# Rescheduling the first SAGE walk: sorting work split into new turn groups, bulk loads moved to the activation queue behind the first gathers, accumulator cleared earlier

A Trainium2 kernel in raw Bass, reviewed for correctness before it was run.

## The reference

~~~python
import numpy as np
import jax
import jax.numpy as jnp
def _softmax(x, axis=-1):
    return jax.nn.softmax(x, axis=axis)
def _gelu(x):
    return jax.nn.gelu(x, approximate=True)
def _silu(x):
    return jax.nn.silu(x)
def _sigmoid(x):
    return jax.nn.sigmoid(x)
def _layernorm(x, axis=-1, eps=1e-05):
    m = jnp.mean(x, axis=axis, keepdims=True)
    v = jnp.var(x, axis=axis, keepdims=True)
    return (x - m) / jnp.sqrt(v + eps)
def _scatter_add(tgt, idx, src, axis=0):
    return tgt.at[idx].add(src)
def _segment_sum(src, seg, n):
    return jax.ops.segment_sum(src, seg, n)
kernel_name = 'mk_gnn_resnorm_d4_gnn_r8_0bbd6f'
def setup_inputs(seed: int=0):
    np.random.seed(seed)
    _w = jnp.asarray
    def _rec_inputs():
        import jax
        import jax.numpy as jnp
        _gk = jax.random.key(seed)
        x = -0.0008691 + 1 * jax.random.normal(jax.random.fold_in(_gk, 1), (12500, 128), jnp.float32)
        src = jax.random.randint(jax.random.fold_in(_gk, 2), (200000,), 0, 12500, jnp.int32)
        dst = jax.random.randint(jax.random.fold_in(_gk, 3), (200000,), 0, 12500, jnp.int32)
        _o = jnp.argsort(dst, stable=True)
        src = src[_o]
        dst = dst[_o]
        return (x, src, dst)
    x, src, dst = _rec_inputs()
    def _L0_gnn_setup():
        import jax, jax.numpy as jnp
        import numpy as np
        N_NODES = 1250
        N_EDGES = 80000
        D = 128
        def _mean_aggregate(x, src, dst, num_nodes):
            msg = x[src]
            summed = jax.ops.segment_sum(msg, dst, num_segments=num_nodes)
            cnt = jax.ops.segment_sum(jnp.ones_like(dst, dtype=x.dtype), dst, num_segments=num_nodes)
            return summed / jnp.maximum(cnt, 1.0)[:, None]
        def _sage_conv(x, src, dst, W_l, b, W_r, num_nodes):
            aggr = _mean_aggregate(x, src, dst, num_nodes)
            return aggr @ W_l + b + x @ W_r
        key = jax.random.key(seed)
        ks = jax.random.split(key, 8)
        s = 1.0 / np.sqrt(D)
        return {'node_fts': jax.random.normal(ks[0], (N_NODES, D), dtype=jnp.float32), 'edge_index': jax.random.randint(ks[1], (2, N_EDGES), 0, N_NODES, dtype=jnp.int64), 'W1_l': jax.random.normal(ks[2], (D, D), dtype=jnp.float32) * s, 'b1': jnp.zeros((D,), dtype=jnp.float32), 'W1_r': jax.random.normal(ks[3], (D, D), dtype=jnp.float32) * s, 'W2_l': jax.random.normal(ks[4], (D, D), dtype=jnp.float32) * s, 'b2': jnp.zeros((D,), dtype=jnp.float32), 'W2_r': jax.random.normal(ks[5], (D, D), dtype=jnp.float32) * s}
    _L0_gnn_all = _L0_gnn_setup()
    _L0_gnn_in = {k: v for k, v in _L0_gnn_all.items() if k in ('W1_l', 'b1', 'W1_r', 'W2_l', 'b2', 'W2_r')}
    del _L0_gnn_all
    def _L1_gnn_setup():
        import jax, jax.numpy as jnp
        import numpy as np
        N, E, D = (12500, 80000, 128)
        BN_EPS = 1e-05
        def _batchnorm(h, gamma, beta):
            mean = jnp.mean(h, axis=0)
            var = jnp.var(h, axis=0)
            return gamma * (h - mean) * jax.lax.rsqrt(var + BN_EPS) + beta
        key = jax.random.key(seed)
        ks = jax.random.split(key, 8)
        x = jax.random.normal(ks[0], (N, D), dtype=jnp.float32)
        edge_index = jax.random.randint(ks[1], (2, E), 0, N, dtype=jnp.int64)
        s = 1.0 / np.sqrt(D)
        W1 = jax.random.uniform(ks[2], (D, D), jnp.float32, -s, s)
        b1 = jax.random.uniform(ks[3], (D,), jnp.float32, -s, s)
        W2 = jax.random.uniform(ks[4], (D, D), jnp.float32, -s, s)
        b2 = jax.random.uniform(ks[5], (D,), jnp.float32, -s, s)
        return {'x': x, 'edge_index': edge_index, 'eps': jnp.array([0.1], dtype=jnp.float32), 'W1': W1, 'b1': b1, 'g1': jnp.ones((D,), jnp.float32), 'beta1': jnp.zeros((D,), jnp.float32), 'W2': W2, 'b2': b2, 'g2': jnp.ones((D,), jnp.float32), 'beta2': jnp.zeros((D,), jnp.float32)}
    _L1_gnn_all = _L1_gnn_setup()
    _L1_gnn_in = {k: v for k, v in _L1_gnn_all.items() if k in ('eps', 'W1', 'b1', 'g1', 'beta1', 'W2', 'b2', 'g2', 'beta2')}
    del _L1_gnn_all
    def _L2_gnn_setup():
        import jax, jax.numpy as jnp
        import numpy as np
        N_NODES = 1250
        N_EDGES = 80000
        IN_CH = 128
        OUT_CH = 128
        key = jax.random.key(seed)
        k1, k2, k3, k4 = jax.random.split(key, 4)
        x = jax.random.normal(k1, (N_NODES, IN_CH), dtype=jnp.float32)
        edge_index = jax.random.randint(k2, (2, N_EDGES), 0, N_NODES, dtype=jnp.int64)
        bound = 1.0 / np.sqrt(2 * IN_CH)
        W = jax.random.uniform(k3, (OUT_CH, 2 * IN_CH), dtype=jnp.float32, minval=-bound, maxval=bound)
        b = jax.random.uniform(k4, (OUT_CH,), dtype=jnp.float32, minval=-bound, maxval=bound)
        return {'x': x, 'W': W, 'b': b, 'edge_index': edge_index}
    _L2_gnn_all = _L2_gnn_setup()
    _L2_gnn_in = {k: v for k, v in _L2_gnn_all.items() if k in ('W', 'b')}
    del _L2_gnn_all
    def _L3_gnn_setup():
        import jax, jax.numpy as jnp
        import numpy as np
        N, E, F_IN, F_OUT = (6250, 200000, 128, 128)
        ALPHA = 0.2
        key = jax.random.key(seed)
        k1, k2, k3, k4 = jax.random.split(key, 4)
        h = jax.random.normal(k1, (N, F_IN), dtype=jnp.float32)
        edge_index = jax.random.randint(k2, (2, E), 0, N, dtype=jnp.int32)
        gain = 1.414
        std_W = gain * np.sqrt(2.0 / (F_IN + F_OUT))
        std_a = gain * np.sqrt(2.0 / (1 + 2 * F_OUT))
        W = std_W * jax.random.normal(k3, (F_IN, F_OUT), dtype=jnp.float32)
        a = std_a * jax.random.normal(k4, (1, 2 * F_OUT), dtype=jnp.float32)
        return {'h': h, 'edge_index': edge_index, 'W': W, 'a': a}
    _L3_gnn_all = _L3_gnn_setup()
    _L3_gnn_in = {k: v for k, v in _L3_gnn_all.items() if k in ('W', 'a')}
    del _L3_gnn_all
    return {'x': x, 'src': src, 'dst': dst, 'L0_gnn_W1_l': _L0_gnn_in['W1_l'], 'L0_gnn_b1': _L0_gnn_in['b1'], 'L0_gnn_W1_r': _L0_gnn_in['W1_r'], 'L0_gnn_W2_l': _L0_gnn_in['W2_l'], 'L0_gnn_b2': _L0_gnn_in['b2'], 'L0_gnn_W2_r': _L0_gnn_in['W2_r'], 'L1_gnn_eps': _L1_gnn_in['eps'], 'L1_gnn_W1': _L1_gnn_in['W1'], 'L1_gnn_b1': _L1_gnn_in['b1'], 'L1_gnn_g1': _L1_gnn_in['g1'], 'L1_gnn_beta1': _L1_gnn_in['beta1'], 'L1_gnn_W2': _L1_gnn_in['W2'], 'L1_gnn_b2': _L1_gnn_in['b2'], 'L1_gnn_g2': _L1_gnn_in['g2'], 'L1_gnn_beta2': _L1_gnn_in['beta2'], 'L2_gnn_W': _L2_gnn_in['W'], 'L2_gnn_b': _L2_gnn_in['b'], 'L3_gnn_W': _L3_gnn_in['W'], 'L3_gnn_a': _L3_gnn_in['a']}
def reference(x, src, dst, L0_gnn_W1_l, L0_gnn_b1, L0_gnn_W1_r, L0_gnn_W2_l, L0_gnn_b2, L0_gnn_W2_r, L1_gnn_eps, L1_gnn_W1, L1_gnn_b1, L1_gnn_g1, L1_gnn_beta1, L1_gnn_W2, L1_gnn_b2, L1_gnn_g2, L1_gnn_beta2, L2_gnn_W, L2_gnn_b, L3_gnn_W, L3_gnn_a):
    import jax
    import jax.numpy as jnp
    def _L0_gnn_ref(node_fts, edge_index, W1_l, b1, W1_r, W2_l, b2, W2_r):
        import jax, jax.numpy as jnp
        import numpy as np
        N_NODES = 1250
        N_EDGES = 80000
        D = 128
        def _mean_aggregate(x, src, dst, num_nodes):
            msg = x[src]
            summed = jax.ops.segment_sum(msg, dst, num_segments=num_nodes)
            cnt = jax.ops.segment_sum(jnp.ones_like(dst, dtype=x.dtype), dst, num_segments=num_nodes)
            return summed / jnp.maximum(cnt, 1.0)[:, None]
        def _sage_conv(x, src, dst, W_l, b, W_r, num_nodes):
            aggr = _mean_aggregate(x, src, dst, num_nodes)
            return aggr @ W_l + b + x @ W_r
        src, dst = (edge_index[0], edge_index[1])
        n = node_fts.shape[0]
        x = jax.nn.relu(_sage_conv(node_fts, src, dst, W1_l, b1, W1_r, n))
        x = jax.nn.relu(_sage_conv(x, src, dst, W2_l, b2, W2_r, n))
        return x
    def _L1_gnn_ref(x, edge_index, eps, W1, b1, g1, beta1, W2, b2, g2, beta2):
        import jax, jax.numpy as jnp
        import numpy as np
        N, E, D = (12500, 80000, 128)
        BN_EPS = 1e-05
        def _batchnorm(h, gamma, beta):
            mean = jnp.mean(h, axis=0)
            var = jnp.var(h, axis=0)
            return gamma * (h - mean) * jax.lax.rsqrt(var + BN_EPS) + beta
        src, dst = (edge_index[0], edge_index[1])
        aggr = jax.ops.segment_sum(x[src], dst, num_segments=x.shape[0])
        h = (1.0 + eps) * x + aggr
        h = jax.nn.relu(_batchnorm(h @ W1.T + b1, g1, beta1))
        h = jax.nn.relu(_batchnorm(h @ W2.T + b2, g2, beta2))
        return h
    def _L2_gnn_ref(x, W, b, edge_index):
        import jax, jax.numpy as jnp
        import numpy as np
        N_NODES = 1250
        N_EDGES = 80000
        IN_CH = 128
        OUT_CH = 128
        src, dst = (edge_index[0], edge_index[1])
        x_i = x[dst]
        x_j = x[src]
        feat = jnp.concatenate([x_i, x_j - x_i], axis=-1)
        msg = feat @ W.T + b
        out = jax.ops.segment_max(msg, dst, num_segments=x.shape[0])
        return jnp.where(jnp.isfinite(out), out, 0.0)
    def _L3_gnn_ref(h, edge_index, W, a):
        import jax, jax.numpy as jnp
        import numpy as np
        N, E, F_IN, F_OUT = (6250, 200000, 128, 128)
        ALPHA = 0.2
        n = h.shape[0]
        row, col = (edge_index[0], edge_index[1])
        Wh = h @ W
        a_src, a_dst = (a[0, :F_OUT], a[0, F_OUT:])
        score = Wh[row] @ a_src + Wh[col] @ a_dst
        edge_e = jnp.exp(-jax.nn.leaky_relu(score, negative_slope=ALPHA))
        e_rowsum = jax.ops.segment_sum(edge_e, row, num_segments=n)
        h_prime = jax.ops.segment_sum(edge_e[:, None] * Wh[col], row, num_segments=n)
        h_prime = h_prime / e_rowsum[:, None]
        return jax.nn.elu(h_prime)
    edge_index = jnp.stack([src, dst])
    x = _layernorm(x + _L0_gnn_ref(x, edge_index, L0_gnn_W1_l, L0_gnn_b1, L0_gnn_W1_r, L0_gnn_W2_l, L0_gnn_b2, L0_gnn_W2_r), axis=-1)
    x = _layernorm(x + _L1_gnn_ref(x, edge_index, L1_gnn_eps, L1_gnn_W1, L1_gnn_b1, L1_gnn_g1, L1_gnn_beta1, L1_gnn_W2, L1_gnn_b2, L1_gnn_g2, L1_gnn_beta2), axis=-1)
    x = _layernorm(x + _L2_gnn_ref(x, L2_gnn_W, L2_gnn_b, edge_index), axis=-1)
    x = _layernorm(x + _L3_gnn_ref(x, edge_index, L3_gnn_W, L3_gnn_a), axis=-1)
    return x
_drawn_inputs = setup_inputs
def setup_inputs(seed=0):
    import zlib
    import numpy as np
    out = dict(_drawn_inputs(seed))
    spreads = {'L0_gnn_b1': (0.0, 0.1),
     'L0_gnn_b2': (0.0, 0.1),
     'L1_gnn_g1': (1.0, 0.2),
     'L1_gnn_beta1': (0.0, 0.1),
     'L1_gnn_g2': (1.0, 0.2),
     'L1_gnn_beta2': (0.0, 0.1)}
    factors = {}
    for name, (base, spread) in spreads.items():
        noise = np.random.default_rng([zlib.crc32(name.encode()), seed]).standard_normal(out[name].shape)
        drawn = base * np.exp(spread * noise) if base else spread * noise
        out[name] = jnp.asarray(drawn.astype(out[name].dtype))
    for name, factor in factors.items():
        out[name] = (out[name] * factor).astype(out[name].dtype)
    return out
~~~

## The kernel before

This version passed the check below.

Parts that the change does not touch are left out, as marked.

~~~python
import concourse.bass as bass
from concourse import mybir
from contextlib import ExitStack
P = 128
D = 128
N_NODES = 12500
N_EDGES = 200000
J = 8
CHUNK = P * J
CHUNKS = -(-N_EDGES // CHUNK)
EDGES = CHUNKS * CHUNK
COLS = CHUNKS * J
BLOCKS = -(-N_NODES // P)
NODES = BLOCKS * P
PAD_NODE = NODES - 1
STEPS = 3 * BLOCKS + 1
EMPTY = STEPS - (CHUNKS + BLOCKS - 1)
ACC_BLOCKS = BLOCKS + EMPTY
TURNS = CHUNKS - 1
RING = 4
LAPS = CHUNKS // RING
ROW = D + 2
G = 2
GROUPS = BLOCKS // G
W = G * P
LOT = 7
LOTS = BLOCKS // LOT
DST_SHIFT = 14
BLOCK_SHIFT = 7
BIG = 3.0e38
LN_EPS = 1e-5
BN_EPS = 1e-5
LRELU_SLOPE = 0.2
SAGE1, SAGE2, GIN, EDGE, GAT = range(5)
WALKS_BEFORE = {SAGE1: 0, SAGE2: 1, GIN: 2, GAT: 3}
SCATTER_AFTER = {SAGE1: 3, SAGE2: 13, GIN: 30, EDGE: 3}
COUNT_TURNS = -(-BLOCKS // 3)
RANK_TURNS = BLOCKS // 2
X_PARTS = LOTS // 2
CONSTS = 15 + X_PARTS
assert COUNT_TURNS + RANK_TURNS < BLOCKS and BLOCKS % 2 == 0
assert CHUNKS % RING == 0 and BLOCKS % G == 0 and GROUPS % 2 == 1 and EMPTY >= 0
assert NODES <= 1 << DST_SHIFT and 1 << BLOCK_SHIFT == P
class Tally:
    def __init__(self, engine, sem):
        self.engine, self.sem, self.n, self.offset = engine, sem, 0, 0
    def up(self, instruction):
        self.n += 1
        instruction.then_inc(self.sem, 1)
    def done(self):
        self.engine.wait_ge(self.sem, self.offset + self.n)
    def link(self, instruction):
        self.up(instruction)
        self.done()
    def enter(self, i, per):
        self.at, self.per, self.offset = self.n, per, i * per
    def leave(self, times):
        assert self.n - self.at == self.per, (self.n - self.at, self.per)
        self.n = self.at + self.per * times
        self.offset = 0
def gnn(nc, A, out):
    fp32, bf16, i32 = mybir.dt.float32, mybir.dt.bfloat16, mybir.dt.int32
    ALU, ACT = mybir.AluOpType, mybir.ActivationFunctionType
    ds = bass.ds
    with ExitStack() as ctx:
        def sb(name, shape, dt=fp32):
            return ctx.enter_context(nc.sbuf_tensor(name, shape, dt))
        def sem(name):
            return ctx.enter_context(nc.semaphore(name))
        def dram(name, shape, dt=fp32):
            return nc.dram_tensor(name, shape, dt, kind="Internal").ap()
# ... lines 72 to 83 left out
        X = sb("X", [P, BLOCKS, D])
        Y = sb("Y", [P, ACC_BLOCKS * D])
# ... lines 86 to 88 left out
        work = sb("work", [P, 2, J * P])
        idx_ring = sb("idx_ring", [P, RING, J], i32)
        pair_ring = sb("pair_ring", [P, RING, J], i32)
        wts = {n: sb("w_" + n, [P, D]) for n in ("l1", "r1", "l2", "r2", "g1", "g2")}
        w_edge = sb("w_edge", [P, 2 * D])
# ... lines 94 to 100 left out
        below = sb("below", [P, P])
        ones = sb("ones", [P, P])
        ones_bf = sb("ones_bf", [P, 1], bf16)
        part_i = sb("part_i", [P, 1], i32)
        iota_f = sb("iota_f", [P, STEPS])
        part_f = sb("part_f", [P, 1])
        first_node = sb("first_node", [P, ACC_BLOCKS])
        samp = sb("samp", [P, 2], i32)
        sampf = sb("sampf", [P, 2])
        srow = sb("srow", [1, CHUNKS], i32)
        chunk_at = sb("chunk_at", [1, 2, STEPS], i32)
        steps_to = sb("steps_to", [1, 2, CHUNKS], i32)
        count = sb("count", [P, 3 * COUNT_TURNS])
        offs = sb("offs", [P, BLOCKS])
        inv = sb("inv", [P, BLOCKS])
        deg = sb("deg", [P, BLOCKS])
        lone = sb("lone", [P, BLOCKS])
        last_i = sb("last_i", [P, BLOCKS], i32)
        pick_idx = sb("pick_idx", [P, 2, LOT], i32)
        mv = sb("mv", [P, BLOCKS, 2])
        rstd = sb("rstd", [P, BLOCKS])
        lmv = sb("lmv", [P, LOT, 2])
        lstat = sb("lstat", [P, LOT, 6])
        bn = sb("bn", [P, 2, 4])
        ps = ctx.enter_context(nc.psum_tensor("ps", [P, 8, 512], fp32))
# ... lines 126 to 128 left out
        acc_wh = acc_flat[:, 0:BLOCKS * ROW].rearrange("p (b r) -> p b r", r=ROW)
        iota_i = acc_flat[:, 0:STEPS].bitcast(i32)
        wts["at"] = Y[:, NODES:NODES + D]
        scan_b = mv[:, :, :].rearrange("p b t -> p (b t)")[:, 0:BLOCKS]
        hot = onehot[:, :, :, :].rearrange("p a j n -> p a (j n)")
        words = Y[:, 0:COLS].bitcast(i32)
        words_src = Y[:, COLS:2 * COLS].bitcast(i32)
        words_dst = (onehot[:, :, :, :].rearrange("p a j n -> p (a j n)")
                     [:, 3 * J * P - COLS:3 * J * P].bitcast(i32))
        work4 = work[:, :, :].rearrange("p a (q f) -> p a q f", f=P)
        fed_b = work4[:, :, 0:2 * G, :]
# ... lines 140 to 151 left out
        SORT = NODES - 4 * COLS
# ... lines 153 to 159 left out
        OWN_BANK, TURN_BANK, MIX_BANK, SIDE_BANK = 0, 3, 5, 7
        def by_chunk(v):
            return v.rearrange("(c p j) -> p c j", p=P, j=J)
        def as_chunks(v):
            return v.rearrange("p (c j) -> p c j", j=J)
        S = {n: sem(n) for n in """
# ... lines 166 to 187 left out
        def grouped(engine, body, first=None, last=None):
# ... lines 189 to 192 left out
            if last:
                last(GROUPS - 1, 0)
        def staged(engine, make, use, chain=None, per=0):
            make(0, 0)
            make(1, 1)
# ... lines 198 to 211 left out
        def _(sp):
            def load(dst, src, s):
                sp.dma_start(dst, src).then_inc(S[s], 16)
            def stage_idx(q, r, c):
                sp.dma_start(idx_ring[:, r, :], idx_src[q][:, ds(c, 1), :].rearrange("p o j -> p (o j)")
# ... lines 217 to 221 left out
            def announce(q, r, lap):
                sp.wait_ge(gathered[r], 16 * J * (q * LAPS + lap + 1))
                sp.sem_inc(S["chunks_here"], 1)
            def feed_gathers(q):
                with sp.Fori(0, LAPS - 1) as lap:
                    for r in range(RING):
                        announce(q, r, lap)
                        stage_idx(q, r, (lap + 1) * RING + r)
                for r in range(RING):
                    announce(q, r, LAPS - 1)
            def first_idx(q):
                for r in range(RING):
                    stage_idx(q, r, r)
            def feed_scatter(q):
# ... lines 236 to 240 left out
                        sp.wait_ge(scattered[r], 16 * J * (lap + 1))
                        settle(sp)
                        stage_place(r, (lap + 1) * RING + r)
                for r in range(RING):
                    sp.wait_ge(scattered[r], 16 * J * (lap0 + n))
            first_idx(SAGE1)
            dst = A["dst_before"][1:EDGES + 1]
            firsts = dst.rearrange("(c e) -> c e", e=CHUNK)
            with nc.allow_non_contiguous_dma(reason="one word per chunk"):
                load(samp[:, 0:1], firsts[1:P + 1, 0:1], "samples_loaded")
                load(samp[0:TURNS - P, 1:2], firsts[P + 1:CHUNKS, 0:1], "samples_loaded")
                load(srow[0:1, 0:TURNS], firsts[1:CHUNKS, 0:1].rearrange("c o -> o c"), "samples_loaded")
            load(as_chunks(raw_key), by_chunk(dst), "keys_loaded")
            load(as_chunks(raw_src), by_chunk(A["src"]), "src_loaded")
            load(raw_dst, dst.rearrange("(p t) -> p t", p=P), "marks_loaded")
            load(raw_prev, A["dst_before"][0:EDGES].rearrange("(p t) -> p t", p=P), "marks_loaded")
            for n, a in (("l1", "W1_l"), ("r1", "W1_r"), ("l2", "W2_l"), ("r2", "W2_r"),
                         ("g1", "gin_W1t"), ("g2", "gin_W2t"), ("at", "gat_Wt")):
                load(wts[n][:, :], A[a], "consts_loaded")
            load(w_edge[:, D:2 * D], A["edge_Wt"][0:P, :], "consts_loaded")
            load(w_edge[:, 0:D], A["edge_Wt"][P:2 * P, :], "consts_loaded")
            load(w_gat[:, 0:D], A["gat_W"], "consts_loaded")
            load(a_cols[:, :], A["gat_a"], "consts_loaded")
            load(vecs[:, :], A["vecs"], "consts_loaded")
            load(sage_bias[:, :, :], A["biases"][0:2, :].rearrange("(o r) f -> o r f", o=1), "consts_loaded")
            load(edge_bias[:, :], A["biases"][2:3, :], "consts_loaded")
            load(eps1[:, :], A["eps"].partition_broadcast(P), "consts_loaded")
            for i in range(X_PARTS):
                at = slice(i * 2 * LOT, (i + 1) * 2 * LOT)
                load(X[:, at, :], A["x"].rearrange("(b p) f -> p b f", p=P)[:, at, :], "consts_loaded")
            feed_gathers(SAGE1)
            sp.wait_ge(S["pair_out"], 16)
            sp.wait_ge(S["starts_out"], 16)
            sp.wait_ge(S["place_out"], 16)
            feed_scatter(SAGE1)
            first_idx(SAGE2)
            sp.wait_ge(stored["sage1"], 16 * GROUPS)
            load(Yn[:, :, :], h1_rows.rearrange("(b p) f -> p b f", p=P), "h1_loaded")
            feed_gathers(SAGE2)
            feed_scatter(SAGE2)
            first_idx(GIN)
            feed_gathers(GIN)
# ... lines 283 to 317 left out
            for r in range(RING):
                sp.wait_ge(row_stored[r], 16 * LAPS)
            feed_scatter(EDGE)
            sp.wait_ge(fed["gat"], 1)
# ... lines 322 to 351 left out
        def _(pool):
# ... lines 353 to 360 left out
            def gathers(q):
                for r in range(RING):
                    if q != GAT:
                        pool.wait_ge(idx_here[r], 16 * (q * LAPS + 1))
                    gather_chunk(q, r)
                if q != EDGE:
                    pool.wait_ge(S["src_tabled" if q == GAT else "tabled"], 2)
                with pool.Fori(1, LAPS) as lap:
                    for r in range(RING):
                        pool.wait_ge(idx_here[r], 16 * (q * LAPS + lap + int(q != GAT)))
                        if q == EDGE:
                            pool.wait_ge(row_stored[r], 16 * lap)
# ... lines 373 to 398 left out
            for r in range(RING):
                pool.wait_ge(row_stored[r], 16 * LAPS)
            with pool.Fori(0, LOTS // 2) as i:
                for half in range(2):
# ... lines 403 to 414 left out
        def _(pe):
# ... lines 416 to 423 left out
            def walk(q, between=None):
                side = int(q == GAT)
                base = WALKS_BEFORE[q] * STEPS
                def step(k, buf):
                    c = pe.value_load(chunk_at[0:1, side, ds(k, 1)], min_val=0, max_val=CHUNKS - 1)
                    pe.wait_ge(S["chunks_here"], c + (q * CHUNKS + 1))
                    if q == GAT:
                        pe.wait_ge(S["weights_ready"], k + 1)
                    else:
                        pe.wait_ge(S["onehot_ready"], k + (base + 1))
                    for j in range(J):
                        last = mm(ps[:, buf, 0:D + 1], onehot[:, buf, j, :],
                                  ring[:, ds((c & (RING - 1)) * J + j, 1), 0:D + 1]
                                  .rearrange("p o f -> p (o f)"),
                                  start=j == 0, stop=j == J - 1)
                    last.then_inc(S["steps_done"], 1)
                step(0, 0)
                parts = ((0, COUNT_TURNS), (COUNT_TURNS, BLOCKS - COUNT_TURNS)) if between else ((0, BLOCKS),)
                for start, turns in parts:
                    if start:
                        between()
                    with pe.Fori(0, turns) as i:
                        for n in (1, 2, 3):
                            step(3 * i + (3 * start + n), n % 3)
            def dense(n, turn_of, mix_of):
                def both(g, half):
                    turn_of(g, half)
                    mix_of(g - 1, 1 - half)
                def last(g, half):
                    if n in ("sage2", "gin1"):
# ... lines 454 to 508 left out
            def sum_counts():
                pe.wait_ge(S["consts_loaded"], 16 * CONSTS)
                mm(ps[:, SIDE_BANK - 1, 0:2], wts["at"][:, :], a_cols[:, :]).then_inc(S["wa_mm"], 1)
                pe.wait_ge(S["counted"], 1)
                mm(ps[:, SIDE_BANK, 0:BLOCKS], below[:, :], count[:, 0:BLOCKS])
                mm(ps[:, SIDE_BANK, P:P + BLOCKS], ones[:, :], count[:, 0:BLOCKS]).then_inc(S["counted_mm"], 1)
            walk(SAGE1, sum_counts)
            pe.wait_ge(S["degrees_ready"], 1)
# ... lines 517 to 531 left out
            def rows_turn(c, r):
                pe.wait_ge(S["chunks_here"], c + (EDGE * CHUNKS + 1))
                for j in range(J):
                    last = turn(ps[:, 2 * (r % 2) + j // 4, (j % 4) * P:(j % 4 + 1) * P],
# ... lines 536 to 566 left out
        def _(act):
            chain = Tally(act, S["act_chain"])
            roots = [0]
            def root():
                roots[0] += 1
                act.wait_ge(S["sqrt_in"], roots[0])
                what = bn[:, 0, 1:2] if roots[0] == 2 else bn[:, 1, 1:2] if roots[0] == 3 else rstd[:, :]
                nc.scalar.activation(what, what, ACT.Sqrt).then_inc(S["sqrt_out"], 1)
            def copy_turned(n, width):
                def f(g, half):
                    act.wait_ge(turned[n], g + 1)
                    nc.scalar.copy(turned_b[:, half, 0:width, :].rearrange("p q n -> p (q n)"),
                                   ps[:, TURN_BANK + half, 0:width * P]).then_inc(copied[n], 1)
                return f
            def dense(first, use):
                def both(g, half):
                    first(g, half)
                    use(g - 1, 1 - half)
                grouped(act, both, first=first, last=use)
            def store_group(n, rows, src, cols):
                act.dma_start(rows.rearrange("(g b p) f -> g p b f", p=P, b=G)[ds(cols, 1), :, :, :]
                              .rearrange("o p b f -> p (o b) f"), src).then_inc(stored[n], 16)
            def use_sage1(g, half):
                act.wait_ge(mixed["sage1"], g + 1)
                to = acc[:, ds(g * G, G), 0:D]
                nc.scalar.activation(to, ps[:, MIX_BANK + half, 0:W].rearrange("p (i f) -> p i f", i=G),
                                     ACT.Relu).then_inc(used["sage1"], 1)
                act.wait_ge(used["sage1"], g + 1)
                store_group("sage1", h1_rows, to, g)
            def send(to, frm, ready, sent):
                act.wait_ge(S[ready], 1)
                act.dma_start(to, frm).then_inc(S[sent], 16)
            send(by_chunk(pair_dram), as_chunks(raw_key), "pair_ready", "pair_out")
            send(starts_dram.rearrange("(p t) -> p t", p=P),
                 Y[:, COLS:COLS + COLS // 2].bitcast(bf16), "starts_ready", "starts_out")
            send(by_chunk(place_dram), as_chunks(place_i.bitcast(i32)), "place_ready", "place_out")
            dense(copy_turned("sage1", 2 * G), use_sage1)
            grouped(act, copy_turned("sage2", 2 * G))
            root()
            with act.Fori(0, LOTS) as m:
                act.wait_ge(S["normed"], m + 1)
                act.dma_start(x1_rows.rearrange("(m b p) f -> m p b f", b=LOT, p=P)[ds(m, 1), :, :, :]
                              .rearrange("o p b f -> p (o b) f"),
                              X[:, ds(m * LOT, LOT), :]).then_inc(S["x1_out"], 16)
            grouped(act, copy_turned("gin1", G))
            root()
            def normed_relu(n, layer):
                def f(g, half):
                    act.wait_ge(used[n], g + 1)
                    nc.scalar.activation(turned_b[:, half, 0:G, :].rearrange("p q n -> p (q n)"),
                                         Y[:, ds(g * W, W)], ACT.Relu, bias=bn[:, layer, 3:4],
                                         scale=bn[:, layer, 2:3]).then_inc(copied[n], 1)
                return f
            act.wait_ge(S["gin_ready"], 1)
            grouped(act, normed_relu("gin2", 0))
            root()
            act.wait_ge(S["gin_ready"], 2)
            grouped(act, normed_relu("gin3", 1))
            root()
            def use_edge(g, half):
                act.wait_ge(mixed["edge"], g + 1)
                to = acc[:, ds(g * G, G), 0:D]
                frm = ps[:, MIX_BANK + half, :].rearrange("p (i f) -> p i f", i=G)
                chain.link(nc.scalar.copy(to, frm[:, :, 0:D]))
                store_group("edge", z_rows, to, g)
            def looped_dense(first, use, per):
                first(0, 0)
                with act.Fori(0, (GROUPS - 1) // 2) as i:
# ... lines 635 to 641 left out
            def rows_copy(c, r):
                act.wait_ge(S["rows_turned"], c + 1)
                nc.scalar.copy(rowsT[:, r % 2, :].rearrange("f (p j) -> f j p", j=J),
                               ps[:, 2 * (r % 2):2 * (r % 2) + 2, :].rearrange("f a (j p) -> f (a j) p", p=P)
                               ).then_inc(S["rows_copied"], 1)
            def back_copy(c, r):
                act.wait_ge(S["back_turned"], c + 1)
                a = 4 + 2 * (r % 2)
                nc.scalar.copy(ring[:, r * J:(r + 1) * J, 0:D],
# ... lines 651 to 662 left out
            def use_gat(g, half):
                act.wait_ge(mixed["gat"], g + 1)
                frm = ps[:, MIX_BANK + half, :].rearrange("p (i f) -> p i f", i=G)
                nc.scalar.copy(inv[:, ds(g * G, G)], frm[:, :, D]).then_inc(used["gat"], 1)
                chain.up(nc.scalar.copy(acc_wh[:, ds(g * G, G), 0:D], frm[:, :, 0:D]))
                chain.link(nc.scalar.copy(acc_wh[:, ds(g * G, G), D + 1:D + 2], frm[:, :, D + 1:D + 2]))
                store_group("gat", wh_rows, acc_wh[:, ds(g * G, G), :], g)
            looped_dense(copy_turned("gat", G), use_gat, 2)
            def weigh(k, n):
                act.wait_ge(S["scores_ready"], k + 1)
                chain.link(nc.scalar.activation(score[:, n % 3, :], score[:, n % 3, :], ACT.Exp, scale=-1.0))
                for j in range(J):
# ... lines 675 to 683 left out
            with act.Fori(0, LOTS // 2) as i:
                chain.enter(i, 2)
                for n in range(2):
                    act.wait_ge(S["h_ready"], 2 * i + n + 1)
                    chain.link(nc.scalar.activation(e_lot[n], h_lot[n], ACT.Relu, scale=-1.0))
                    nc.scalar.activation(e_lot[n], e_lot[n], ACT.Exp, scale=-1.0).then_inc(S["e_ready"], 1)
# ... lines 690 to 692 left out
        def _(dve):
# ... lines 694 to 699 left out
            def path_tables(side, mask, tabled, mm_done):
# ... lines 701 to 713 left out
                up(v.scalar_tensor_tensor(out=sampf[:, 0:1], in0=samp[:, 0:1], scalar=0.0, in1=part_f[:, :],
                                          op0=ALU.add, op1=ALU.add))
                up(v.scalar_tensor_tensor(out=sampf[0:TURNS - P, 1:2], in0=samp[0:TURNS - P, 1:2],
                                          scalar=float(P), in1=part_f[0:TURNS - P, :], op0=ALU.add, op1=ALU.add))
                link(v.scalar_tensor_tensor(out=steps_to[:, side, 0:TURNS], in0=srow[:, 0:TURNS], scalar=1.0,
                                            in1=iota_f[0:1, 0:TURNS], op0=ALU.add, op1=ALU.add))
                up(v.tensor_scalar(before[:, 0, :], iota_f[:, :], sampf[:, 0:1], None, ALU.is_gt))
                v.tensor_scalar(before[0:TURNS - P, 1, :], iota_f[0:TURNS - P, :], sampf[0:TURNS - P, 1:2],
# ... lines 722 to 729 left out
            def one_hot(side, k, buf, c=None):
                c = chunk_of(side, k) if c is None else c
                return c, v.scalar_tensor_tensor(
                    out=onehot[:, buf, :, :], in0=wide(key[:, ds(c * J, J)], P),
                    scalar=first_node[:, ds(block_of(k, c), 1)],
                    in1=iota_f[:, 0:P].unsqueeze(1).to_broadcast([P, J, P]), op0=ALU.subtract, op1=ALU.is_equal)
            def add_step(q, k, buf, c=None):
                base = WALKS_BEFORE[q] * STEPS
                c = chunk_of(int(q == GAT), k) if c is None else c
                to = acc[:, ds(block_of(k, c), 1), :].rearrange("p o f -> p (o f)")
                dve.wait_ge(S["acc_done"], k + (base + WALKS_BEFORE[q] + 1))
                dve.wait_ge(S["steps_done"], k + (base + 1))
                v.tensor_tensor(to, to, ps[:, buf, 0:D + 1], ALU.add).then_inc(S["acc_done"], 1)
            def clear_acc():
                v.memset(acc[:, :, :], 0.0).then_inc(S["acc_done"], 1)
            def walk(q, parts=((BLOCKS, 1, None, 0),), between=None):
                clear_acc()
                _, ins = one_hot(0, 0, 0)
                ins.then_inc(S["onehot_ready"], 1)
                start = 0
                for turns, triples, hook, per in parts:
                    if start:
                        between(start)
                    with dve.Fori(0, turns) as i:
                        chain.enter(i, per)
                        c = chunk_of(0, 3 * triples * i + 3 * start)
                        for n in range(1, 3 * triples + 1):
                            k = 3 * triples * i + (3 * start + n)
                            c_next, ins = one_hot(0, k, n % 3)
                            ins.then_inc(S["onehot_ready"], 1)
                            add_step(q, k - 1, (n - 1) % 3, c)
                            c = c_next
                        if hook:
                            hook(i)
                        chain.leave(turns)
                    start += turns * triples
                assert start == BLOCKS
                add_step(q, STEPS - 1, (STEPS - 1) % 3)
                dve.wait_ge(S["acc_done"], (WALKS_BEFORE[q] + 1) * (STEPS + 1))
            def walk_gat():
                def step(k, n, c, c_next_at, c_before=None):
                    buf = n % 3
                    _, ins = one_hot(1, k, buf, c)
                    up(ins)
                    b = block_of(k, c) if not isinstance(k, int) or k else 0
                    c_next = c_next_at and chunk_of(1, k + 1)
                    chain.done()
                    up(v.tensor_tensor(products, onehot[:, buf, :, :],
                                       Y[:, ds(b * P, P)].unsqueeze(1).to_broadcast([P, J, P]), ALU.mult))
                    if c_before is not None:
                        add_step(GAT, k - 2, (n - 2) % 3, c_before)
                    chain.done()
                    link(v.tensor_reduce(score[:, buf, :], products, mybir.AxisListType.X, ALU.add))
                    dve.wait_ge(S["chunks_here"], c + (GAT * CHUNKS + 1))
                    link(v.tensor_tensor(score[:, buf, :], score[:, buf, :],
                                         ring[:, ds((c & (RING - 1)) * J, J), D + 1], ALU.add))
                    v.scalar_tensor_tensor(out=score[:, buf, :], in0=score[:, buf, :], scalar=LRELU_SLOPE,
                                           in1=score[:, buf, :], op0=ALU.mult, op1=ALU.max
# ... lines 788 to 808 left out
                dve.wait_ge(S["acc_done"], 4 * (STEPS + 1))
            def norm_stats(at, n, first_block):
                settle(dve)
                for i in range(n):
# ... lines 813 to 819 left out
            def norm_scale():
                chain.done()
                v.tensor_scalar(rstd[:, :], mv[:, :, 1], LN_EPS, None, ALU.add).then_inc(S["sqrt_in"], 1)
                roots[0] += 1
                dve.wait_ge(S["sqrt_out"], roots[0])
                link(v.reciprocal(rstd[:, :], rstd[:, :]))
            def norm_block(b, to=None):
                at = X[:, ds(b, 1), :].rearrange("p o f -> p (o f)")
                return v.tensor_scalar(at if to is None else to, at, mv[:, ds(b, 1), 0:1].rearrange("p o t -> p (o t)"),
# ... lines 829 to 845 left out
            def norm_groups(n, out_of):
# ... lines 847 to 855 left out
                staged(dve, norm, out_of)
            def chained_groups(body, per, first=None, last=None):
                (first or body)(0, 0)
                with dve.Fori(0, (GROUPS - 1) // 2) as i:
# ... lines 860 to 878 left out
                return ps[:, which + half, 0:W].rearrange("p (i f) -> p i f", i=G)
            dve.wait_ge(S["iotas"], 2)
            up(v.tensor_copy(iota_f[:, :], iota_i[:, :]))
            up(v.tensor_copy(part_f[:, :], part_i[:, :]))
            up(v.memset(ones[:, :], 1.0))
            up(v.memset(ones_bf[:, :], 1.0))
            up(v.memset(ring[:, :, D:ROW], 1.0))
            chain.done()
            up(v.tensor_scalar(first_node[:, :], iota_f[:, 0:ACC_BLOCKS], float(P), None, ALU.mult))
            up(v.tensor_scalar(below[:, :], iota_f[:, 0:P], part_f[:, :], None, ALU.is_gt))
            up(v.tensor_scalar(ident[:, :], iota_f[:, 0:P], part_f[:, :], None, ALU.is_equal))
            chain.done()
            dve.sem_inc(S["ready_consts"], 1)
            dve.wait_ge(S["samples_loaded"], 16 * 3)
            path_tables(0, 0, S["tabled"], S["tables_mm"])
            dve.wait_ge(S["keys_loaded"], 16)
            link(v.tensor_copy(key[:, :], raw_key))
            dve.wait_ge(S["src_loaded"], 16)
            up(v.tensor_scalar(place_i.bitcast(i32), raw_src, BLOCK_SHIFT, None, ALU.logical_shift_right))
            link(v.tensor_scalar(raw_key, raw_key, DST_SHIFT, None, ALU.logical_shift_left))
            up(v.tensor_copy(bucket, place_i.bitcast(i32)))
            up(v.memset(place, 0.0))
            v.tensor_tensor(raw_key, raw_key, raw_src, ALU.bitwise_or).then_inc(S["pair_ready"], 1)
            def count_bucket(h):
                link(v.tensor_scalar(mine, bucket, iota_f[:, ds(h, 1)], 0.0, ALU.is_equal, ALU.add,
                                   accum_out=count[:, ds(h, 1)]))
            def count_three(i):
                for n in range(3):
                    count_bucket(3 * i + n)
            def other_constants():
                dve.wait_ge(S["marks_loaded"], 16 * 2)
                dve.wait_ge(S["pair_out"], 16)
                link(v.tensor_tensor(is_start, raw_dst, raw_prev, ALU.is_equal))
                link(v.tensor_scalar(is_start, is_start, 2.0, -1.0, ALU.mult, ALU.add))
                v.tensor_scalar(Y[:, COLS:COLS + COLS // 2].bitcast(bf16), is_start, BIG, None, ALU.mult
                                ).then_inc(S["starts_ready"], 1)
                dve.wait_ge(S["consts_loaded"], 16 * CONSTS)
                up(v.tensor_tensor(w_edge[:, D:2 * D], w_edge[:, D:2 * D], w_edge[:, 0:D], ALU.subtract))
                up(v.tensor_scalar(eps1[:, :], eps1[:, :], 1.0, None, ALU.add))
                dve.wait_ge(S["wa_mm"], 1)
                link(v.tensor_copy(w_gat[:, D:D + 2], ps[:, SIDE_BANK - 1, 0:2]))
            def bucket_starts():
                dve.sem_inc(S["counted"], 1)
                dve.wait_ge(S["counted_mm"], 1)
                link(v.tensor_copy(offs[:, :], side[:, P:P + BLOCKS]))
                link(v.tensor_tensor_scan(out=count[:, 0:BLOCKS], data0=offs[:, :], data1=offs[:, :], initial=0.0,
                                          op0=ALU.add, op1=ALU.max))
                link(v.tensor_tensor(offs[:, :], count[:, 0:BLOCKS], offs[:, :], ALU.subtract))
                link(v.tensor_tensor(offs[:, :], offs[:, :], side[:, 0:BLOCKS], ALU.add))
            def rank_bucket(h):
                link(v.tensor_scalar(mine, bucket, iota_f[:, ds(h, 1)], None, ALU.is_equal))
                link(v.tensor_tensor_scan(out=rank, data0=mine, data1=mine, initial=offs[:, ds(h, 1)],
                                          op0=ALU.add, op1=ALU.max))
                settle(dve)
                link(v.copy_predicated(place, mine.bitcast(mybir.dt.int16), rank))
            def rank_two(i):
                rank_bucket(2 * i)
                rank_bucket(2 * i + 1)
            def between(start):
                if start == COUNT_TURNS:
                    other_constants()
                    bucket_starts()
                else:
                    v.tensor_scalar(place_i.bitcast(i32), place, -1.0, None, ALU.add).then_inc(S["place_ready"], 1)
            side = ps[:, SIDE_BANK, :]
            walk(SAGE1, ((COUNT_TURNS, 1, count_three, 3), (RANK_TURNS, 1, rank_two, 6),
                         (BLOCKS - COUNT_TURNS - RANK_TURNS, 1, None, 0)), between)
            link(v.tensor_copy(deg[:, :], acc[:, 0:BLOCKS, D]))
            up(v.tensor_scalar(inv[:, :], deg[:, :], 1.0, None, ALU.max))
            v.tensor_scalar(lone[:, :], deg[:, :], 1.0, None, ALU.min).then_inc(S["degrees_ready"], 1)
            dve.wait_ge(S["degrees_ready"], 1)
            link(v.reciprocal(inv[:, :], inv[:, :]))
            link(v.tensor_scalar(lone[:, :], lone[:, :], -1.0, 1.0, ALU.mult, ALU.add))
            staged(dve, feed("sage1", lambda g, half: mean(g, half, X)), lambda g, half: None)
            dve.wait_ge(S["counted_mm"], 2)
            link(v.tensor_copy(scan_b[:, :], side[:, 3 * P:3 * P + BLOCKS]))
            link(v.tensor_tensor_scan(out=rstd[:, :], data0=scan_b[:, :], data1=scan_b[:, :], initial=0.0,
                                      op0=ALU.add, op1=ALU.max))
            link(v.tensor_tensor(scan_b[:, :], rstd[:, :], scan_b[:, :], ALU.subtract))
            link(v.tensor_tensor(scan_b[:, :], scan_b[:, :], side[:, 2 * P:2 * P + BLOCKS], ALU.add))
            link(v.scalar_tensor_tensor(out=scan_b[:, :], in0=scan_b[:, :], scalar=-1.0, in1=deg[:, :],
                                        op0=ALU.add, op1=ALU.add))
            link(v.tensor_scalar(last_i[:, :], scan_b[:, :], 0.0, None, ALU.max))
            dve.wait_ge(stored["sage1"], 16 * GROUPS)
            walk(SAGE2)
            def sage2_out(g, half):
                dve.wait_ge(mixed["sage2"], g + 1)
                v.scalar_tensor_tensor(out=x_group(g), in0=mix_out(half), scalar=0.0, in1=x_group(g),
                                       op0=ALU.max, op1=ALU.add).then_inc(used["sage2"], 1)
                dve.wait_ge(used["sage2"], g + 1)
                norm_stats(lambda i: X[:, ds(g * G + i, 1), :].rearrange("p o f -> p (o f)"), G, g * G)
# ... lines 970 to 983 left out
            def gin_out(n, layer):
                def f(g, half):
# ... lines 986 to 988 left out
                    ins.then_inc(used[n], 1)
                    dve.wait_ge(used[n], g + (1 if n == "gin1" else 2))
                    settle(dve)
                    gin_stats(g)
                return f
            def gin_scale(layer):
                chain.done()
                link(v.bn_aggr(bn[:, layer, 0:2], stats[:, :, :].rearrange("p g t -> p (g t)")))
                v.tensor_scalar(bn[:, layer, 1:2], bn[:, layer, 1:2], BN_EPS, None, ALU.add).then_inc(S["sqrt_in"], 1)
                roots[0] += 1
                dve.wait_ge(S["sqrt_out"], roots[0])
# ... lines 1000 to 1017 left out
            def gin3_out(g, half):
                dve.wait_ge(mixed["gin3"], g + 1)
                v.tensor_tensor(x_group(g), x_group(g), mix_out(half), ALU.add).then_inc(used["gin3"], 1)
                dve.wait_ge(used["gin3"], g + 2)
                settle(dve)
# ... lines 1023 to 1074 left out
            v.tensor_scalar(idx_ring[:, :, :], pair_ring[:, :, :], DST_SHIFT, None,
                            ALU.logical_shift_right).then_inc(S["first_idx_ready"], 1)
            dve.wait_ge(S["words_loaded"], 16)
            v.tensor_scalar(words_dst, words, DST_SHIFT, None, ALU.logical_shift_right).then_inc(S["words_ready"], 1)
            up(v.tensor_scalar(words_src, words, (1 << DST_SHIFT) - 1, None, ALU.bitwise_and))
            dve.wait_ge(mixed["gat"], GROUPS)
# ... lines 1081 to 1117 left out
def kernel(x, src, dst, L0_gnn_W1_l, L0_gnn_b1, L0_gnn_W1_r, L0_gnn_W2_l, L0_gnn_b2, L0_gnn_W2_r,
# ... lines 1119 to 1143 left out
    A = {n: nc.dram_tensor("in_" + n, a.shape, mybir.dt.from_np(a.dtype), kind="ExternalInput").ap()
         for n, a in arrays.items()}
    out = nc.dram_tensor("out", (N_NODES, D), mybir.dt.float32, kind="ExternalOutput").ap()
# ... lines 1147 to 1150 left out
~~~

## The change

The change shortens the start of the kernel. The key load is split into four parts. The source, mark and feature loads move to the activation queue, released by `chunks_here`, so that they do not compete with the first gathers. The vector engine clears the accumulator while waiting for samples and begins the walk with two plain turns. It then counts four buckets per turn, and ranks three buckets per double turn with the last two in a turn of their own.

~~~diff
--- before.py
+++ after.py
@@ -33,13 +33,15 @@
 LRELU_SLOPE = 0.2
 SAGE1, SAGE2, GIN, EDGE, GAT = range(5)
 WALKS_BEFORE = {SAGE1: 0, SAGE2: 1, GIN: 2, GAT: 3}
 SCATTER_AFTER = {SAGE1: 3, SAGE2: 13, GIN: 30, EDGE: 3}
-COUNT_TURNS = -(-BLOCKS // 3)
-RANK_TURNS = BLOCKS // 2
+PLAIN_TURNS = 2
+COUNT_TURNS = -(-BLOCKS // 4)
+RANK_TURNS = BLOCKS // 3
+LAST_RANKS = BLOCKS % 3
 X_PARTS = LOTS // 2
 CONSTS = 15 + X_PARTS
-assert COUNT_TURNS + RANK_TURNS < BLOCKS and BLOCKS % 2 == 0
+assert PLAIN_TURNS + COUNT_TURNS + 2 * RANK_TURNS + 1 < BLOCKS and LAST_RANKS
 assert CHUNKS % RING == 0 and BLOCKS % G == 0 and GROUPS % 2 == 1 and EMPTY >= 0
 assert NODES <= 1 << DST_SHIFT and 1 << BLOCK_SHIFT == P
 class Tally:
     def __init__(self, engine, sem):
@@ -109,9 +111,9 @@
         sampf = sb("sampf", [P, 2])
         srow = sb("srow", [1, CHUNKS], i32)
         chunk_at = sb("chunk_at", [1, 2, STEPS], i32)
         steps_to = sb("steps_to", [1, 2, CHUNKS], i32)
-        count = sb("count", [P, 3 * COUNT_TURNS])
+        count = sb("count", [P, 4 * COUNT_TURNS])
         offs = sb("offs", [P, BLOCKS])
         inv = sb("inv", [P, BLOCKS])
         deg = sb("deg", [P, BLOCKS])
         lone = sb("lone", [P, BLOCKS])
@@ -249,12 +251,11 @@
             with nc.allow_non_contiguous_dma(reason="one word per chunk"):
                 load(samp[:, 0:1], firsts[1:P + 1, 0:1], "samples_loaded")
                 load(samp[0:TURNS - P, 1:2], firsts[P + 1:CHUNKS, 0:1], "samples_loaded")
                 load(srow[0:1, 0:TURNS], firsts[1:CHUNKS, 0:1].rearrange("c o -> o c"), "samples_loaded")
-            load(as_chunks(raw_key), by_chunk(dst), "keys_loaded")
-            load(as_chunks(raw_src), by_chunk(A["src"]), "src_loaded")
-            load(raw_dst, dst.rearrange("(p t) -> p t", p=P), "marks_loaded")
-            load(raw_prev, A["dst_before"][0:EDGES].rearrange("(p t) -> p t", p=P), "marks_loaded")
+            for i in range(RING):
+                at = slice(i * LAPS, (i + 1) * LAPS)
+                load(as_chunks(raw_key)[:, at, :], by_chunk(dst)[:, at, :], "keys_loaded")
             for n, a in (("l1", "W1_l"), ("r1", "W1_r"), ("l2", "W2_l"), ("r2", "W2_r"),
                          ("g1", "gin_W1t"), ("g2", "gin_W2t"), ("at", "gat_Wt")):
                 load(wts[n][:, :], A[a], "consts_loaded")
             load(w_edge[:, D:2 * D], A["edge_Wt"][0:P, :], "consts_loaded")
@@ -264,11 +265,8 @@
             load(vecs[:, :], A["vecs"], "consts_loaded")
             load(sage_bias[:, :, :], A["biases"][0:2, :].rearrange("(o r) f -> o r f", o=1), "consts_loaded")
             load(edge_bias[:, :], A["biases"][2:3, :], "consts_loaded")
             load(eps1[:, :], A["eps"].partition_broadcast(P), "consts_loaded")
-            for i in range(X_PARTS):
-                at = slice(i * 2 * LOT, (i + 1) * 2 * LOT)
-                load(X[:, at, :], A["x"].rearrange("(b p) f -> p b f", p=P)[:, at, :], "consts_loaded")
             feed_gathers(SAGE1)
             sp.wait_ge(S["pair_out"], 16)
             sp.wait_ge(S["starts_out"], 16)
             sp.wait_ge(S["place_out"], 16)
@@ -437,9 +435,10 @@
                                   .rearrange("p o f -> p (o f)"),
                                   start=j == 0, stop=j == J - 1)
                     last.then_inc(S["steps_done"], 1)
                 step(0, 0)
-                parts = ((0, COUNT_TURNS), (COUNT_TURNS, BLOCKS - COUNT_TURNS)) if between else ((0, BLOCKS),)
+                counted = PLAIN_TURNS + COUNT_TURNS
+                parts = ((0, counted), (counted, BLOCKS - counted)) if between else ((0, BLOCKS),)
                 for start, turns in parts:
                     if start:
                         between()
                     with pe.Fori(0, turns) as i:
@@ -592,12 +591,24 @@
                 nc.scalar.activation(to, ps[:, MIX_BANK + half, 0:W].rearrange("p (i f) -> p i f", i=G),
                                      ACT.Relu).then_inc(used["sage1"], 1)
                 act.wait_ge(used["sage1"], g + 1)
                 store_group("sage1", h1_rows, to, g)
+            def bring(to, frm, s, chunks):
+                act.wait_ge(S["chunks_here"], chunks)
+                act.dma_start(to, frm).then_inc(S[s], 16)
+            for i in range(RING):
+                at = slice(i * LAPS, (i + 1) * LAPS)
+                bring(as_chunks(raw_src)[:, at, :], by_chunk(A["src"])[:, at, :], "src_loaded", 1)
             def send(to, frm, ready, sent):
                 act.wait_ge(S[ready], 1)
                 act.dma_start(to, frm).then_inc(S[sent], 16)
             send(by_chunk(pair_dram), as_chunks(raw_key), "pair_ready", "pair_out")
+            bring(raw_dst, A["dst_before"][1:EDGES + 1].rearrange("(p t) -> p t", p=P), "marks_loaded", RING)
+            bring(raw_prev, A["dst_before"][0:EDGES].rearrange("(p t) -> p t", p=P), "marks_loaded", RING)
+            for i in range(X_PARTS):
+                at = slice(i * 2 * LOT, (i + 1) * 2 * LOT)
+                bring(X[:, at, :], A["x"].rearrange("(b p) f -> p b f", p=P)[:, at, :], "consts_loaded",
+                      RING + 1 + i)
             send(starts_dram.rearrange("(p t) -> p t", p=P),
                  Y[:, COLS:COLS + COLS // 2].bitcast(bf16), "starts_ready", "starts_out")
             send(by_chunk(place_dram), as_chunks(place_i.bitcast(i32)), "place_ready", "place_out")
             dense(copy_turned("sage1", 2 * G), use_sage1)
@@ -741,16 +752,15 @@
                 dve.wait_ge(S["steps_done"], k + (base + 1))
                 v.tensor_tensor(to, to, ps[:, buf, 0:D + 1], ALU.add).then_inc(S["acc_done"], 1)
             def clear_acc():
                 v.memset(acc[:, :, :], 0.0).then_inc(S["acc_done"], 1)
-            def walk(q, parts=((BLOCKS, 1, None, 0),), between=None):
-                clear_acc()
+            def walk(q, parts=((BLOCKS, 1, None, 0, None),)):
+                if q != SAGE1:
+                    clear_acc()
                 _, ins = one_hot(0, 0, 0)
                 ins.then_inc(S["onehot_ready"], 1)
                 start = 0
-                for turns, triples, hook, per in parts:
-                    if start:
-                        between(start)
+                for turns, triples, hook, per, after in parts:
                     with dve.Fori(0, turns) as i:
                         chain.enter(i, per)
                         c = chunk_of(0, 3 * triples * i + 3 * start)
                         for n in range(1, 3 * triples + 1):
@@ -762,8 +772,10 @@
                         if hook:
                             hook(i)
                         chain.leave(turns)
                     start += turns * triples
+                    if after:
+                        after()
                 assert start == BLOCKS
                 add_step(q, STEPS - 1, (STEPS - 1) % 3)
                 dve.wait_ge(S["acc_done"], (WALKS_BEFORE[q] + 1) * (STEPS + 1))
             def walk_gat():
@@ -887,25 +899,27 @@
             up(v.tensor_scalar(first_node[:, :], iota_f[:, 0:ACC_BLOCKS], float(P), None, ALU.mult))
             up(v.tensor_scalar(below[:, :], iota_f[:, 0:P], part_f[:, :], None, ALU.is_gt))
             up(v.tensor_scalar(ident[:, :], iota_f[:, 0:P], part_f[:, :], None, ALU.is_equal))
             chain.done()
+            clear_acc()
             dve.sem_inc(S["ready_consts"], 1)
             dve.wait_ge(S["samples_loaded"], 16 * 3)
             path_tables(0, 0, S["tabled"], S["tables_mm"])
-            dve.wait_ge(S["keys_loaded"], 16)
+            dve.wait_ge(S["keys_loaded"], 16 * RING)
             link(v.tensor_copy(key[:, :], raw_key))
-            dve.wait_ge(S["src_loaded"], 16)
-            up(v.tensor_scalar(place_i.bitcast(i32), raw_src, BLOCK_SHIFT, None, ALU.logical_shift_right))
-            link(v.tensor_scalar(raw_key, raw_key, DST_SHIFT, None, ALU.logical_shift_left))
-            up(v.tensor_copy(bucket, place_i.bitcast(i32)))
-            up(v.memset(place, 0.0))
-            v.tensor_tensor(raw_key, raw_key, raw_src, ALU.bitwise_or).then_inc(S["pair_ready"], 1)
             def count_bucket(h):
                 link(v.tensor_scalar(mine, bucket, iota_f[:, ds(h, 1)], 0.0, ALU.is_equal, ALU.add,
                                    accum_out=count[:, ds(h, 1)]))
-            def count_three(i):
-                for n in range(3):
-                    count_bucket(3 * i + n)
+            def count_four(i):
+                for n in range(4):
+                    count_bucket(4 * i + n)
+            def words_and_buckets():
+                dve.wait_ge(S["src_loaded"], 16 * RING)
+                up(v.tensor_scalar(place_i.bitcast(i32), raw_src, BLOCK_SHIFT, None, ALU.logical_shift_right))
+                link(v.tensor_scalar(raw_key, raw_key, DST_SHIFT, None, ALU.logical_shift_left))
+                up(v.tensor_copy(bucket, place_i.bitcast(i32)))
+                v.tensor_tensor(raw_key, raw_key, raw_src, ALU.bitwise_or).then_inc(S["pair_ready"], 1)
+                link(v.memset(place, 0.0))
             def other_constants():
                 dve.wait_ge(S["marks_loaded"], 16 * 2)
                 dve.wait_ge(S["pair_out"], 16)
                 link(v.tensor_tensor(is_start, raw_dst, raw_prev, ALU.is_equal))
@@ -917,8 +931,9 @@
                 up(v.tensor_scalar(eps1[:, :], eps1[:, :], 1.0, None, ALU.add))
                 dve.wait_ge(S["wa_mm"], 1)
                 link(v.tensor_copy(w_gat[:, D:D + 2], ps[:, SIDE_BANK - 1, 0:2]))
             def bucket_starts():
+                other_constants()
                 dve.sem_inc(S["counted"], 1)
                 dve.wait_ge(S["counted_mm"], 1)
                 link(v.tensor_copy(offs[:, :], side[:, P:P + BLOCKS]))
                 link(v.tensor_tensor_scan(out=count[:, 0:BLOCKS], data0=offs[:, :], data1=offs[:, :], initial=0.0,
@@ -930,20 +945,21 @@
                 link(v.tensor_tensor_scan(out=rank, data0=mine, data1=mine, initial=offs[:, ds(h, 1)],
                                           op0=ALU.add, op1=ALU.max))
                 settle(dve)
                 link(v.copy_predicated(place, mine.bitcast(mybir.dt.int16), rank))
-            def rank_two(i):
-                rank_bucket(2 * i)
-                rank_bucket(2 * i + 1)
-            def between(start):
-                if start == COUNT_TURNS:
-                    other_constants()
-                    bucket_starts()
-                else:
-                    v.tensor_scalar(place_i.bitcast(i32), place, -1.0, None, ALU.add).then_inc(S["place_ready"], 1)
+            def rank_three(i):
+                for n in range(3):
+                    rank_bucket(3 * i + n)
+            def rank_last(i):
+                for h in range(BLOCKS - LAST_RANKS, BLOCKS):
+                    rank_bucket(h)
+            def places():
+                v.tensor_scalar(place_i.bitcast(i32), place, -1.0, None, ALU.add).then_inc(S["place_ready"], 1)
             side = ps[:, SIDE_BANK, :]
-            walk(SAGE1, ((COUNT_TURNS, 1, count_three, 3), (RANK_TURNS, 1, rank_two, 6),
-                         (BLOCKS - COUNT_TURNS - RANK_TURNS, 1, None, 0)), between)
+            rest = BLOCKS - (PLAIN_TURNS + COUNT_TURNS + 2 * RANK_TURNS + 1)
+            walk(SAGE1, ((PLAIN_TURNS, 1, None, 0, words_and_buckets), (COUNT_TURNS, 1, count_four, 4, bucket_starts),
+                         (RANK_TURNS, 2, rank_three, 9, None), (1, 1, rank_last, 3 * LAST_RANKS, places),
+                         (rest, 1, None, 0, None)))
             link(v.tensor_copy(deg[:, :], acc[:, 0:BLOCKS, D]))
             up(v.tensor_scalar(inv[:, :], deg[:, :], 1.0, None, ALU.max))
             v.tensor_scalar(lone[:, :], deg[:, :], 1.0, None, ALU.min).then_inc(S["degrees_ready"], 1)
             dve.wait_ge(S["degrees_ready"], 1)
~~~

## The check

The check is the build for the chip, then a run in the instruction-level simulator with its race detector on. The run must end, and the outputs must be finite and agree with the reference within bounds. The ways it can end:

A. it passes
B. a data race: two accesses to the same memory (SBUF, PSUM or DRAM) that nothing orders, a PSUM bank conflict among them
C. a semaphore race: a wait that different increments can meet, or an increment or clear that is not ordered with a wait and can change what the wait sees
D. deadlock or hang: instructions wait on each other for ever, whether the build finds the cycle, the simulator stops, or the run times out
E. NaN or inf turns up in an output or on the way
F. wrong values: finite, but they differ from the reference by more than the check allows
G. a read of memory that was never written or still holds another tile's data, or an access out of bounds
H. the build refuses the kernel: no space, an operand or instruction that the hardware rules do not allow, or a check of the builder such as low-precision accumulation
I. the chip stops the program with an error

## The review, before the run

**Constants.** BLOCKS = 98, CHUNKS = 196, STEPS = 295, LAPS = 49. COUNT_TURNS = 25, RANK_TURNS = 32, LAST_RANKS = 2, rest = 98 − 92 = 6.

**Walk parts.**
- The vector parts cover 2 + 25 + 2·32 + 1 + 6 = 98 triples, so `assert start == BLOCKS` holds.
- Every part starts at a multiple of three steps and a double turn advances six, so `n % 3` still equals k mod 3 and the three one-hot/PSUM buffers rotate as before.
- The last k is 3·92 + 15 + 3 = 294 = STEPS − 1.
- The tensor engine splits at `counted = PLAIN_TURNS + COUNT_TURNS` = 27. On the vector side `bucket_starts` also runs after turn 27, so `sum_counts` meets it at the same step.

**Tally counts.**
- `count_four` makes 4 links, declared 4.
- `rank_three` makes 3·3 = 9, declared 9.
- `rank_last` makes 6, declared `3 * LAST_RANKS` = 6.
- `words_and_buckets` and `bucket_starts` run outside the loops, with offset 0.

**Bucket coverage.** Counting reaches h = 99, inside the 100-column `count` and the 295-column `iota_f`. Ranking covers 0..95, then 96 and 97. `offs` is ready before the first rank turn, and `places` runs after the last linked `copy_predicated`.

**Loads.**
- Four slices of 49 chunks make 196, and the waits on `keys_loaded` and `src_loaded` are now `16 * RING`.
- `marks_loaded` still receives two loads.
- `consts_loaded` gets 15 loads from SP and 7 from ACT. Both visible consumers wait for all `16 * CONSTS`, so sharing it between queues leaves no ambiguous partial count.

**Deadlock.**
- ACT needs `chunks_here >= 1` for src. The first four gathers do not depend on src or on ACT.
- The vector engine stops at `src_loaded` only after step 6. `pair_ready` follows, which releases the pair store.
- Marks need 4 chunks and X needs 5 to 11. These arrive during the count turns, which need nothing further from ACT.
- Before `sum_counts`, PE has finished step 81. The sorted random edges put that near chunk 54, well past 11.
- `other_constants` therefore gets marks, `pair_out`, constants and `wa_mm` without a cycle. The starts and place stores come later in ACT order, and SP waits for them only after `feed_gathers(SAGE1)`.

**Reuse of memory.**
- The raw buffers and X were formerly loaded at kernel start and stayed live until their use. Delaying their writes cannot create a new overlap with scratch that coexisted with them.
- `raw_key` is copied to `key` under `link` before it is shifted, and `is_start` still waits for `pair_out`.
- `link(v.memset(place, 0.0))` also waits for the `bucket` copy, so the first `count_bucket` is ordered. `place` was already unordered against the OR in the old version, so the two do not overlap.
- X is read by `mean` after the walk, and the vector engine has waited for all of `consts_loaded` by then.

**Early clear.** `clear_acc()` now precedes `path_tables`. `iota_i` lies in `acc_flat`, but `up(v.tensor_copy(iota_f[:, :], iota_i[:, :]))` is followed by `chain.done()`, so the memset cannot overtake the read. The first add waits for `acc_done >= 1`. The other walks still clear for themselves, so the totals of STEPS + 1 per walk are unchanged.

**Least trust.** The early clear deserves the least. The storage behind `before` in `path_tables` is not shown. If it lay in `acc_flat`, the mask would be left in the accumulator or race with the memset. A smaller doubt is an omitted `walk` call that still passes four-element parts, which would fail at build.

**Space and numerics.** `count` grows by one word per partition. The arithmetic is the same; only its schedule moved.

Chances: A 0.87, B 0.04, C 0.01, D 0.02, E 0.01, F 0.02, G 0.01, H 0.02, I 0.00.
Forecast: A

## The result

The version passed the check.

## Which parts matter

Each of these was run through the same check:

- the change without its part at lines 596 to 600 (from `def send(to, frm, ready, sent):`) of the kernel before: deadlocked ("DeadlockException: Deadlock detected! / simulate(): machine quiescent with 10 timeline(s) still parked — deadlock: /   core 0 I-2822: parked on SemWait { wait: SyncWait { sync_type: semaphore, id: 114, ant_name: Some("onehot_ready"), wait_mode: sem_ge_reg, wait_value: None, wait_reg: Some("PE_tmp_2818") }, receive_overhead_ns: 12 }")
- the change without its part at lines 891 to 901 (from `dve.sem_inc(S["ready_consts"], 1)`) of the kernel before: read memory that it had not written, or went out of bounds ("RuntimeError: Attempt to read data for sbuf tensor Y (id: 8) accessed memory that's partially uninitialized")

## Why

The risk was in moving work between engines: loads that one queue issued at the start now depend on walk progress, and walk progress depends on those loads.

**Loads and their counts.** `words_and_buckets` waits for `16 * RING` on `src_loaded`, and the only issuer left is the ACT loop of four `bring` calls. The run without the ACT part shows the link. SP no longer loads src, marks or X, so nothing raises `src_loaded`. In code order the DVE wait stands after the two plain turns and before the next turns' one-hots. DVE can issue one-hots 0 to 6 and then stops. PE runs steps 0 to 6 and needs the next `onehot_ready`. The report shows a wait parked on exactly that semaphore; DVE's own wait is not in the printed text.

**Why the full change has no such cycle.** The src loads wait only for `chunks_here` at 1, and the first four gathers need neither DVE's word preparation nor ACT. ACT reaches `pair_ready` after src, and DVE posts `pair_ready` directly after consuming src. Marks need four chunks and X needs 5 to 11. PE meets `16 * CONSTS` in `sum_counts` only after steps 0 to 81, when the walk is far past those chunks for evenly spread edges. The 15 SP loads and 7 ACT loads give the 22 that `CONSTS` counts.

**Four slices, one semaphore.** `keys_loaded` is awaited at `16 * RING`, the whole total, so the copy into `key` cannot start early. The run without the part around `ready_consts` restores the waits of 16 for keys and src, and it stopped on a partly uninitialised read of `Y`. That fits a copy of `raw_key` with slices missing. The views are in left-out lines, so the evidence does not say whether `raw_key` or `raw_src` was read. That run also drops the early `clear_acc()` and prepares the words before the walk as well. It therefore does not test the clear alone. With the full waits kept and only the clear missing, the first `add_step` would lack its `acc_done` increment and hang (not run).

**Early clear.** `iota_i` lies in `acc_flat`. Its copy to `iota_f` is marked with `up` and followed by `chain.done()` before the memset, so the read is finished. `if q != SAGE1` prevents a second clear, which keeps `STEPS + 1` increments per walk.

**The split between PE and DVE.** PE breaks at `counted = PLAIN_TURNS + COUNT_TURNS`, which is 27 turns, and DVE posts `counted` after the same 27. Had PE kept 25, it would wait for `counted` with steps 0 to 75 done. DVE's `sem_inc` stands after two further turns, whose add of step 76 needs `steps_done` at 77. Each would wait for the other (not run).

**Turn counts.** 2 + 25 + 64 + 1 + 6 = 98, and each part starts on a multiple of three steps, so `n % 3` still names the right buffer. `rank_three` links nine times and `rank_last` six, as declared; `leave` would assert otherwise. Ranking covers 0 to 95, then 96 and 97. Counting runs to 99, which the widened `count` holds.

**Not settled.** Safety of the X loads rests on how fast chunks advance for the drawn edges. No assert bounds it, and only the checked input is shown to end.

## On a chip

The pass does not show that holding the bulk loads back makes the start faster on a chip. The page "DMA: Bandwidth & Descriptors" of the Trainium skill says that DMAs from all issuing engines share the same 16 DMA engines, so, apart from issue time saved on SP, a gain from moving the loads would have to come from when they are issued; no timing is shown.

## The review in hindsight

The forecast was right. The deciding step was the deadlock count: "The first four gathers do not depend on src or on ACT", followed by DVE needing src only after step 6. The run without the ACT loads ended in a deadlock that fits that dependency. The review also checked that the waits on `keys_loaded` and `src_loaded` match the four slices; the other run, which puts back the waits of 16 along with other lines, ended in an uninitialised read.

One step rests on the kind of input: "The sorted random edges put that near chunk 54, well past 11". That is an average for this kind of input, not something the code enforces. With edges so uneven that the walk passes many blocks before many chunks, PE could wait in `sum_counts` for X loads that themselves wait for later chunks (not run). For the drawn input the run ended; the margin was not printed. The early clear, named as least trusted, was closed for `iota_i` by `chain.done()`, and the storage it doubted sits in left-out lines.

## What to carry to other kernels

When one load is split into several on one semaphore, raise every wait to the new total; the page "DMA: Bandwidth & Descriptors" of the Trainium skill says only the full count means all the data has landed. When loads move to another queue behind a progress semaphore, list what that progress needs and confirm that none of it lies behind a consumer of the loads. If a loop is cut so that two engines can meet in the middle, derive both cuts from the same number.
